# A change to a kernel

A Trainium2 kernel in Tile for eight cores. Each change is traced through the code before it is run; then its result is given, and at the end why.

## The inputs

From the reference program:

~~~python
kernel_name = 'mk_recurrent_d1_jaxref_r8_79795c'
~~~

The reference program's inputs, by name, type and shape, before any split over the cores:

~~~text
L0_attn_X: bfloat16 [8, 512, 128]
L0_attn_W_KQV: bfloat16 [384, 128]
L0_attn_W_O: bfloat16 [128, 128]
L0_ffn_norm_scale: bfloat16 [128]
L0_ffn_gate_w: bfloat16 [128, 8]
L0_ffn_gate_b: bfloat16 [8]
L0_ffn_mlp1_w: bfloat16 [8, 128, 512]
L0_ffn_mlp1_b: bfloat16 [8, 512]
L0_ffn_mlp2_w: bfloat16 [8, 256, 128]
L0_ffn_mlp2_b: bfloat16 [8, 128]
~~~

## The kernel

This version passes the check below.

~~~python
from contextlib import ExitStack
import numpy as np
import ml_dtypes
import concourse.bass as bass
from concourse import libnrt, mybir
BF = mybir.dt.bfloat16
F32 = mybir.dt.float32
ACT = mybir.ActivationFunctionType
ALU = mybir.AluOpType
ENG = mybir.EngineType
NH, DH, S, D, E = 16, 8, 512, 128, 8
ALPHA, LIMIT, EPS = 1.702, 7.0, 1e-5
SILU_CAP = ALPHA * LIMIT / (1.0 + float(np.exp(-ALPHA * LIMIT)))
def input_shard_spec():
    return {"L0_attn_X": (("core_a", "core_b", "hbm"), None, None)}
def _tables():
    bf = ml_dtypes.bfloat16
    p = np.arange(128)
    inv = 1.0 / 10000.0 ** (2.0 * ((p % DH) // 2) / DH)
    ang = inv[:, None] * np.arange(S)[None, :]
    sgn = np.where(p % 2 == 0, -1.0, 1.0)[:, None]
    rot = np.concatenate([np.cos(ang), sgn * np.sin(ang)], axis=1).astype(bf)
    qpos = (2 * np.arange(64)[None, :] + np.arange(2)[:, None]).reshape(1, 128)
    causal = np.where(qpos < p[:, None], -1e30, 0.0)
    idm = np.concatenate([np.eye(128), np.eye(128)[p ^ 1], causal], axis=1).astype(bf)
    iota = np.tile(np.arange(8, dtype=np.float32), (128, 1))
    hm = ((p[:, None] // DH) % 4 == np.arange(4)[None, :]).astype(np.float32)
    return rot, idm, np.concatenate([iota, hm], axis=1).astype(np.float32)
def bview(t, offset, dims):
    a = t[:] if not isinstance(t, bass.AP) else t
    return bass.AP(a.tensor, a.offset + offset, [list(a.ap[0])] + [list(d) for d in dims])
def kernel(tc, ins, outs):
    nc = tc.nc
    X = ins["L0_attn_X"]
    out = outs[0]
    rot_np, idm_np, io_np = _tables()
    rot_d = nc.inline_tensor(rot_np, name="tab_rot")
    idm_d = nc.inline_tensor(idm_np, name="tab_idm")
    io_d = nc.inline_tensor(io_np, name="tab_io")
    wt_d = nc.dram_tensor("wt_scratch", [8, S], BF)
    with (
        tc.sbuf_pool(name="sb", bufs=1) as sb,
        tc.sbuf_pool(name="wk", bufs=3) as wk,
        tc.psum_pool(name="ps", bufs=2) as ps,
        ExitStack() as late,
        tc.manual_schedule(engines={ENG.PE, ENG.Activation, ENG.DVE, ENG.Pool}),
    ):
        x = sb.tile([128, 4, D], BF, name="x")
        nc.sync.dma_start(out=x[:].rearrange("p (h j) d -> p h (j d)", h=2),
                          in_=X[0].rearrange("(h p j) d -> p h (j d)", h=2, j=2))
        idt = sb.tile([128, 384], BF, name="idt")
        nc.scalar.dma_start(out=idt[:], in_=idm_d[:, :])
        ident = idt[:, 0:128]
        nsc = sb.tile([128, 1], BF, name="nsc")
        nc.gpsimd.dma_start(out=nsc[:], in_=ins["L0_ffn_norm_scale"][:].unsqueeze(1))
        gw = sb.tile([128, E], BF, name="gw")
        nc.gpsimd.dma_start(out=gw[:], in_=ins["L0_ffn_gate_w"][:, :])
        b1 = sb.tile([128, E, 4], BF, name="b1")
        nc.gpsimd.dma_start(out=b1[:], in_=ins["L0_ffn_mlp1_b"][:, :].rearrange("e (p k) -> p e k", k=4))
        gb = sb.tile([128, E], BF, name="gb")
        nc.gpsimd.dma_start(out=gb[:], in_=ins["L0_ffn_gate_b"][:].partition_broadcast(128))
        io = sb.tile([128, 12], F32, name="io")
        nc.gpsimd.dma_start(out=io[:], in_=io_d[:, :])
        b2r = sb.tile([8, D], BF, name="b2r")
        nc.gpsimd.dma_start(out=b2r[:], in_=ins["L0_ffn_mlp2_b"][:, :])
        w1 = sb.tile([128, E, 512], BF, name="w1")
        def load_w1(e0, e1):
            nc.sync.dma_start(out=w1[:, e0:e1, :], in_=ins["L0_ffn_mlp1_w"][e0:e1].rearrange("e d f -> d e f"))
        wkqv = sb.tile([128, 3, D], BF, name="wkqv")
        nc.sync.dma_start(out=wkqv[:], in_=ins["L0_attn_W_KQV"][:, :].rearrange("(c e) d -> e c d", e=128))
        load_w1(0, 2)
        wo = sb.tile([128, D], BF, name="wo")
        nc.sync.dma_start(out=wo[:], in_=ins["L0_attn_W_O"][:, :])
        rot = sb.tile([128, 2 * S], BF, name="rot")
        nc.sync.dma_start(out=rot[:], in_=rot_d[:, :])
        C, Sn = rot[:, 0:S], rot[:, S:2 * S]
        load_w1(2, 5)
        load_w1(5, 8)
        w2 = sb.tile([128, E, 2, D], BF, name="w2")
        nc.sync.dma_start(out=w2[:], in_=ins["L0_ffn_mlp2_w"][:, :, :].rearrange("e (p c) d -> p e c d", c=2))
        warm = sb.tile([128, 1], F32, name="warm")
        nc.vector.memset(warm[:], 1.0)
        nc.scalar.activation(warm[:], warm[:], ACT.Sqrt)
        dummy = sb.tile([128, S], BF, name="dummy")
        nc.vector.memset(dummy[:], 0.0)
        every = sb.tile([128, 2, 8, 2 * D], BF, name="every")
        nc.vector.memset(every[:], 0.0)
        wpad = sb.tile([128, 4, 128], BF, name="wpad")
        nc.gpsimd.memset(wpad[:], 0.0)
        NPZ = 8
        pzs = [sb.tile([128, 4, 256], BF, name=f"pz{i}") for i in range(NPZ)]
        b2p = sb.tile([128, D], BF, name="b2p")
        st = sb.tile([128, 4, 6], F32, name="st")
        mv = sb.tile([128, 4, 2], F32, name="mv")
        for t in range(4):
            nc.vector.bn_stats(st[:, t, :], x[:, t, :])
        for t in range(4):
            nc.vector.bn_aggr(mv[:, t, :], st[:, t, :])
        mean, var = mv[:, :, 0], mv[:, :, 1]
        ve = sb.tile([128, 2, 4], F32, name="ve")
        s8 = sb.tile([128, 2, 4], F32, name="s8")
        r8 = sb.tile([128, 2, 4], F32, name="r8")
        nm1 = sb.tile([128, 4], F32, name="nm1")
        nc.vector.tensor_scalar(ve[:, 0, :], var, EPS, None, ALU.add)
        nc.vector.tensor_scalar(ve[:, 1, :], var, 1.0 + EPS, EPS * EPS, ALU.mult, ALU.add)
        nc.scalar.activation(s8[:], ve[:], ACT.Sqrt)
        nc.scalar.activation(warm[:], warm[:], ACT.Silu)
        ns32 = sb.tile([128, 1], F32, name="ns32")
        nc.scalar.copy(ns32[:], nsc[:])
        nc.vector.reciprocal(r8[:], s8[:])
        r1 = r8[:, 0, :]
        nc.vector.scalar_tensor_tensor(nm1[:], mean, -1.0, r1, ALU.mult, ALU.mult)
        xn = sb.tile([128, 4, D], BF, name="xn")
        zt = sb.tile([128, 4, D], BF, name="zt")
        for t in range(4):
            nc.vector.tensor_scalar(zt[:, t, :], x[:, t, :], mv[:, t, 0:1], r8[:, 1, t:t + 1], ALU.subtract, ALU.mult)
        for t in range(4):
            nc.scalar.activation(xn[:, t, :], x[:, t, :], ACT.Identity, scale=r1[:, t:t + 1], bias=nm1[:, t:t + 1])
        b1g = sb.tile([128, E, 2], F32, name="b1g")
        b1l = sb.tile([128, E, 2], F32, name="b1l")
        b1v = b1[:].rearrange("p e (c two) -> p e c two", two=2)
        nc.scalar.mul(b1g[:], b1v[:, :, :, 0], ALPHA)
        tT = sb.tile([128, S], BF, name="tT")
        xnT = sb.tile([128, S], BF, name="xnT")
        wT = sb.tile([128, 6, 128], BF, name="wT")
        wTp = sb.tile([128, S], BF, name="wTp")
        wB = sb.tile([128, E, S], BF, name="wB")
        sl = sb.tile([128, E, 2, S], BF, name="sl")
        kr = sb.tile([128, S], BF, name="kr")
        qr = sb.tile([128, S], BF, name="qr")
        vx = sb.tile([128, 4, NH, DH + 1], BF, name="vx")
        qm = sb.tile([128, 4, S], BF, name="qm")
        kmh = sb.tile([128, 4, S], BF, name="kmh")
        def w1s(e, c, lin):
            return bview(w1, e * 512 + 2 * c + lin, [[4, 128]])
        gts = {}
        def glu_mm(e):
            g = gts[e] = ps.tile([128, 2, S], F32, tag="s", name="g")
            for c in range(2):
                nc.tensor.matmul(g[:, c, :], lhsT=w1s(e, c, 0), rhs=tT[:], start=True, stop=True)
        def silu(e):
            for c in range(2):
                nc.scalar.activation(sl[:, e, c, :], gts[e][:, c, :], ACT.Silu, scale=ALPHA, bias=b1g[:, e, c:c + 1])
        def silu_gate(e):
            glu_mm(e)
            silu(e)
        with tc.psum_pool(name="pm", bufs=4) as pm:
            def mtile(shape, dt=F32):
                return pm.tile(shape, dt, tag="m", name="m")
            pt = mtile([128, S])
            for _ in range(10):
                nc.tensor.matmul(pt[:], lhsT=dummy[:, 0:128], rhs=dummy[:], start=True, stop=True)
            pa = mtile([128, 4, 128])
            for c in range(2):
                nc.tensor.matmul(pa[:, 2 * c:2 * c + 2, :], lhsT=wkqv[:, c, :], rhs=idt[:, 0:256], start=True, stop=True)
            pb_ = mtile([128, 2, 128], BF)
            nc.tensor.transpose(pb_[:, 0, :], wkqv[:, 2, :], ident)
            nc.tensor.transpose(pb_[:, 1, :], wo[:], ident)
            nc.gpsimd.tensor_scalar(b1l[:], b1v[:, :, :, 1], 1.0, None, ALU.add)
            nc.gpsimd.memset(vx[:], 1.0)
            nc.gpsimd.memset(qm[:], 0.0)
            nc.gpsimd.memset(b2p[:], 0.0)
            nc.gpsimd.tensor_scalar(b2p[0:8, :], b2r[:], ALPHA, None, ALU.mult)
            for pz in pzs:
                nc.gpsimd.memset(pz[:, :, 0:64], 0.0)
            pt = mtile([128, S], BF)
            for t in range(4):
                nc.tensor.transpose(pt[:, t * 128:(t + 1) * 128], zt[:, t, :], ident)
            nc.vector.tensor_scalar(tT[:], pt[:], ns32[:], None, ALU.mult)
            nc.vector.tensor_copy(wT[:, 0:4, :], pa[:])
            nc.vector.tensor_copy(wT[:, 4:6, :], pb_[:])
            lg_p = mtile([128, 4, E])
            for t in range(4):
                nc.tensor.matmul(lg_p[:, t, :], lhsT=tT[:, t * 128:(t + 1) * 128], rhs=gw[:], start=True, stop=True)
            glu_mm(0)
            glu_mm(1)
            silu(0)
            lg = sb.tile([128, 4, E], F32, name="lg")
            nc.vector.tensor_tensor(lg[:], lg_p[:], gb[:].unsqueeze(1).to_broadcast([128, 4, E]), ALU.add)
            mx = sb.tile([128, 4, 8], F32, name="mx")
            mi = sb.tile([128, 4, 8], mybir.dt.uint32, name="mi")
            mif = sb.tile([128, 4, 8], F32, name="mif")
            for t in range(4):
                nc.vector.max(mx[:, t, :], lg[:, t, :])
            for t in range(4):
                nc.vector.max_index(mi[:, t, :], mx[:, t, :], lg[:, t, :])
            dv = sb.tile([128, 4], F32, name="dv")
            pk = sb.tile([128, 2, 4], F32, name="pk")
            nc.vector.tensor_tensor(dv[:], mx[:, :, 0], mx[:, :, 1], ALU.subtract)
            nc.vector.tensor_copy(mif[:], mi[:])
            th = sb.tile([128, 4], F32, name="th")
            nc.scalar.activation(th[:], dv[:], ACT.Tanh, scale=0.5)
            silu(1)
            pt = mtile([128, S])
            for t in range(4):
                nc.tensor.matmul(bview(pt, (t // 2) * 256 + t % 2, [[2, 128]]), lhsT=xn[:, t, :], rhs=ident,
                                 start=True, stop=True, skip_group_check=True)
            nc.vector.tensor_copy(xnT[:], pt[:])
            iob = io[:, 0:8].unsqueeze(1).to_broadcast([128, 4, 8])
            eqs = [sb.tile([128, 4, 8], F32, name=f"eq{k}") for k in range(2)]
            for k in range(2):
                nc.vector.tensor_tensor(eqs[k][:], iob, mif[:, :, k:k + 1].to_broadcast([128, 4, 8]), ALU.is_equal)
            for k in range(2):
                nc.vector.tensor_scalar(pk[:, k, :], th[:], (0.5 - k) / ALPHA, 0.5 / ALPHA, ALU.mult, ALU.add)
            for k in range(2):
                nc.vector.tensor_tensor(eqs[k][:], eqs[k][:], pk[:, k, :].unsqueeze(2).to_broadcast([128, 4, 8]), ALU.mult)
            nc.vector.tensor_tensor(wpad[:, :, 0:8], eqs[0][:], eqs[1][:], ALU.add)
            def rot_mm(ci):
                p1 = mtile([128, S])
                nc.tensor.matmul(p1[:], lhsT=wT[:, 2 * ci, :], rhs=xnT[:], start=True, stop=True)
                p2 = mtile([128, S])
                nc.tensor.matmul(p2[:], lhsT=wT[:, 2 * ci + 1, :], rhs=xnT[:], start=True, stop=True)
                return p1, p2
            def rot_mul(ps12):
                t1 = wk.tile([128, S], BF, name="rp1")
                nc.vector.tensor_tensor(t1[:], ps12[0][:], C, ALU.mult)
                t2 = wk.tile([128, S], BF, name="rp2")
                nc.vector.tensor_tensor(t2[:], ps12[1][:], Sn, ALU.mult)
                return t1, t2
            def kmask(eng, j):
                eng.tensor_scalar(kmh[:, j, :], kr[:], io[:, 8 + j:9 + j], None, ALU.mult)
            kps = rot_mm(0)
            glu_mm(2)
            silu(2)
            qps = rot_mm(1)
            kt = rot_mul(kps)
            nc.gpsimd.tensor_tensor(kr[:], kt[0][:], kt[1][:], ALU.add)
            pt = mtile([128, S], BF)
            for t in range(4):
                nc.tensor.transpose(pt[:, t * 128:(t + 1) * 128], wpad[:, t, :], ident)
            nc.vector.tensor_copy(wTp[:], pt[:])
            nc.sync.dma_start(out=wt_d[:, :], in_=wTp[0:8, :])
            nc.sync.dma_start(out=wB[:, 0:2, :], in_=wt_d[0:2, :].partition_broadcast(128))
            nc.sync.dma_start(out=wB[:, 2:8, :], in_=wt_d[2:8, :].partition_broadcast(128))
            silu_gate(3)
            qt = rot_mul(qps)
            nc.gpsimd.tensor_tensor(qr[:], qt[0][:], qt[1][:], ALU.add)
            kmask(nc.vector, 0)
            for g in range(4):
                nc.gpsimd.tensor_copy(qm[32 * g:32 * g + 32, g, :], qr[32 * g:32 * g + 32, :])
            kmask(nc.gpsimd, 1)
            pv = mtile([128, 4, D])
            for t in range(4):
                nc.tensor.matmul(pv[:, t, :], lhsT=xnT[:, t * 128:(t + 1) * 128], rhs=wT[:, 4, :], start=True, stop=True)
            silu_gate(4)
            silu_gate(5)
            nc.scalar.copy(vx[:, :, :, 0:DH], pv[:].rearrange("p t (h d) -> p t h d", d=DH))
        pl = late.enter_context(tc.psum_pool(name="pl", bufs=2, reuse_waits="tile"))
        py = late.enter_context(tc.psum_pool(name="py", bufs=1, reuse_waits="tile"))
        y_p = py.tile([128, 4, D], F32, tag="y", name="y_p")
        mine = sb.tile([128, 4, D], BF, name="mine")
        att = sb.tile([128, 4, D], BF, name="att")
        gate = sb.tile([128, 4, D], F32, name="gate")
        z = sb.tile([128, 4, D], F32, name="z")
        tz = sb.tile([128, 4, D], F32, name="tz")
        rsc = float(DH) ** -0.5
        lcs, scs, acts, pbs, sps, ops = {}, {}, {}, {}, {}, {}
        def ltile(shape, dt=F32):
            return pl.tile(shape, dt, tag="l", name="l")
        def lin(e):
            lc = wk.tile([128, 2, S], BF, name="lc")
            for c in range(2):
                l = ltile([128, S])
                nc.tensor.matmul(l[:], lhsT=w1s(e, c, 1), rhs=tT[:], start=True, stop=True)
                nc.vector.tensor_tensor(lc[:, c, :], l[:], b1l[:, e, c:c + 1].to_broadcast([128, S]), ALU.add)
            lcs[e] = lc
        def glu(e):
            lc = lcs[e]
            sc = wk.tile([128, 2, S], BF, name="sc")
            nc.vector.tensor_scalar(sc[:], sl[:, e], SILU_CAP, None, ALU.min)
            nc.vector.tensor_scalar(lc[:], lc[:], LIMIT + 1.0, 1.0 - LIMIT, ALU.min, ALU.max)
            nc.vector.tensor_tensor(sc[:], sc[:], wB[:, e, :].unsqueeze(1).to_broadcast([128, 2, S]), ALU.mult)
            scs[e] = sc
        def product(e, eng):
            act = wk.tile([128, 2, S], BF, name="act")
            eng.tensor_tensor(act[:], lcs[e][:], scs[e][:], ALU.mult)
            acts[e] = act
        def second(e):
            act = acts[e]
            for t in (2, 3, 0, 1):
                for c in range(2):
                    nc.tensor.matmul(y_p[:, t, :], lhsT=act[:, c, t * 128:(t + 1) * 128], rhs=w2[:, e, c, :],
                                     start=(e == 0 and t == 2 and c == 0), stop=(e == E - 1 and c == 1),
                                     skip_group_check=True)
        def second_bias():
            for t in range(4):
                nc.tensor.matmul(y_p[:, t, :], lhsT=wTp[:, t * 128:(t + 1) * 128], rhs=b2p[:], start=False, stop=False,
                                 skip_group_check=True)
        def ffn_gate(half):
            r = slice(2 * half, 2 * half + 2)
            nc.vector.tensor_tensor(z[:, r, :], y_p[:, r, :], xn[:, r, :], ALU.add)
            nc.scalar.activation(tz[:, r, :], z[:, r, :], ACT.Tanh, scale=0.5)
        def ffn_gate2(half):
            r = slice(2 * half, 2 * half + 2)
            nc.vector.scalar_tensor_tensor(gate[:, r, :], tz[:, r, :], 1.0, z[:, r, :], ALU.add, ALU.mult)
        def heads(u):
            j, g = u // 2, 2 * (u % 2)
            return (4 * g + j, 4 * g + 4 + j)
        def scores(u, half, diag, mask_on_pe):
            sp = ps.tile([128, 2, S], F32, tag="s", name="sp")
            def mm(hh, h, kb, p0, n, off, jst, start):
                nc.tensor.matmul(bview(sp, hh * S + off, [[jst, 2], [1, n]]),
                                 lhsT=kmh[:, h % 4, kb * 128:(kb + 1) * 128],
                                 rhs=bview(qm, (h // 4) * S + 256 * half + 2 * p0, [[1, 2], [2, n]]),
                                 start=start, stop=True, skip_group_check=True)
            for hh, h in enumerate(heads(u)):
                if diag:
                    mm(hh, h, 2 * half, 0, 128, 128, 256, True)
                    mm(hh, h, 2 * half + 1, 64, 64, 64, 256, False)
                    if mask_on_pe:
                        nc.tensor.matmul(bview(sp, hh * S + 64, [[64, 2], [256, 2], [1, 64]]), lhsT=ident,
                                         rhs=bview(idt, 256, [[0, 2], [64, 2], [1, 64]]),
                                         start=False, stop=True, skip_group_check=True)
                else:
                    mm(hh, h, 0, 0, 128, 0, 128, True)
                    mm(hh, h, 1, 0, 128, 256, 128, False)
            if diag:
                pb = pzs[npz[0] % NPZ]
                npz[0] += 1
                nc.scalar.activation(pb[:, :, 64:256], bview(sp, 64, [[256, 4], [1, 192]]), ACT.Exp, scale=rsc)
            else:
                pb = wk.tile([128, 2, S], BF, name="pb", bufs=4)
                nc.scalar.activation(pb[:], sp[:], ACT.Exp, scale=rsc)
            pbs[u, half, diag] = pb
        npz = [0]
        def pool_mask(u, half):
            v = bview(pbs[u, half, True], 64, [[512, 2], [256, 2], [64, 2], [1, 64]])
            nc.gpsimd.affine_select(out=v, in_=v, pattern=[[0, 2], [1, 2], [0, 2], [2, 64]], base=0,
                                    channel_multiplier=-1, compare_op=ALU.is_ge, fill=0.0)
        def values(u, half, diag):
            first = half not in ops
            if first:
                ops[half] = py.tile([128, 2, NH, DH + 1], F32, tag="o", name="o_p")
            o_p, pb = ops[half], pbs[u, half, diag]
            for hh, h in enumerate(heads(u)):
                st = first and hh == 0
                for j in range(2):
                    if diag:
                        blocks = [(2 * half, 256 * j + 128), (2 * half + 1, 256 * j)]
                    else:
                        blocks = [(0, 128 * j), (1, 256 + 128 * j)]
                    for i, (kb, off) in enumerate(blocks):
                        nc.tensor.matmul(o_p[:, j, h, :], lhsT=bview(pb, hh * S + off, [[1, 128]]),
                                         rhs=vx[:, kb, h, :], start=st, stop=False,
                                         skip_group_check=True)
                        st = False
        sums = {}
        def out_norm(half):
            o_p = ops[half]
            rc = wk.tile([128, 2, NH], F32, name="rc")
            nc.vector.reciprocal(rc[:], o_p[:, :, :, DH])
            a = att[:, 2 * half:2 * half + 2, :].rearrange("p t (h d) -> p t h d", d=DH)
            for t in range(2):
                nc.vector.tensor_tensor(a[:, t], o_p[:, t, :, 0:DH],
                                        rc[:, t, :].unsqueeze(2).to_broadcast([128, NH, DH]), ALU.mult)
        def out_proj(half):
            at_p = ltile([128, 2, 128], BF)
            for t in range(2):
                nc.tensor.transpose(at_p[:, t, :], att[:, 2 * half + t, :], ident)
            aT = wk.tile([128, 2, 128], BF, name="aT")
            nc.vector.tensor_copy(aT[:], at_p[:])
            s_p = ltile([128, 2, D])
            for t in range(2):
                nc.tensor.matmul(s_p[:, t, :], lhsT=aT[:, t, :], rhs=wT[:, 5, :], start=True, stop=True)
            sums[half] = s_p
        def out_gate(half):
            r = slice(2 * half, 2 * half + 2)
            sg = wk.tile([128, 2, D], F32, name="sg")
            nc.vector.tensor_tensor(sg[:], sums[half][:], gate[:, r, :], ALU.mult)
            nc.vector.scalar_tensor_tensor(mine[:, r, :], sg[:], 0.5, x[:, r, :], ALU.mult, ALU.add)
        ev = []
        def at(t, fn, *a):
            ev.append((t, len(ev), fn, a))
        T0 = 12.7
        for e in range(6, E):
            at(12.2 + 1.15 * (e - 5), silu_gate, e)
        at(16.6, kmask, nc.gpsimd, 2)
        at(19.5, kmask, nc.gpsimd, 3)
        d = T0
        for e in range(E):
            on_dve = e in (0, 6, 7)
            at(d - 0.3, lin, e)
            at(d + 1.2, glu, e)
            d += 2.37
            at(d, product, e, nc.vector if on_dve else nc.gpsimd)
            at(d + (1.8 if on_dve else 4.4), second, e)
            d += 0.6 if on_dve else 0
        at(24, second_bias)
        units = []
        for u in range(8):
            units += [(u, 1, True, 0.70), (u, 1, False, 0.905)]
        units += [(u, 0, True, 0.70) for u in range(8)]
        t = 18.0
        for i, (u, half, diag, dur) in enumerate(units):
            on_pool = diag and (u < 6 if half else u < 4)
            at(t - 0.9, scores, u, half, diag, not on_pool)
            if on_pool:
                at(t + dur, pool_mask, u, half)
            at(t + dur + (3.2 if on_pool else 0.4), values, u, half, diag)
            t += dur
            if i == 15:
                at(t + 0.6, out_norm, 1)
                at(t + 2.5, out_proj, 1)
        t_moe = d + 2.4
        at(t + 0.6, out_norm, 0)
        at(t_moe - 0.01, ffn_gate, 1)
        at(t_moe, ffn_gate, 0)
        at(t + 0.61, out_proj, 0)
        at(t_moe + 0.9, ffn_gate2, 1)
        at(t_moe + 1.0, ffn_gate2, 0)
        at(t_moe + 1.1, out_gate, 1)
        at(t + 1.4, out_gate, 0)
        for _, _, fn, a in sorted(ev, key=lambda r: r[:2]):
            fn(*a)
        outv = out[:, :, :].rearrange("b (h p j) d -> p h b (j d)", h=2, j=2)
        with tc.collective(replica_groups=[list(range(8))], shared_outs=[every[:]], sems=2) as cc:
            for half in (1, 0):
                sem = cc.sems[half]
                part = mine[:, 2 * half:2 * half + 2, :].rearrange("p j d -> p (j d)")
                for arm in tc.SwitchCoreId([ENG.Pool], n=128):
                    rank = arm.logical % 8
                    phys = [libnrt.logical_to_physical_core_id(arm.logical - rank + r, 0) for r in range(8)]
                    masks = [libnrt.get_dma_mask_from_physical(p, phys[0]) for p in phys]
                    if rank:
                        cc.remote_dma(every[:, half, rank, :], part, remote_sem=sem,
                                      pid=phys[0] % 8, routing_id=arm.pa.rid, dma_engine_mask=masks[rank])
                    else:
                        cc.wait_entry_barrier(synchronizes=[])
                        cc.wait_inc(sem, sum(bin(m).count("1") for m in masks[1:]), acquire=[every[:, half, 1:8, :]])
                nc.sync.dma_start(out=outv[:, half, 0, :], in_=part)
                nc.sync.dma_start(out=outv[:, half, 1:8, :], in_=every[:, half, 1:8, :])
~~~

## The check

Each version is built for the chip and then run in the instruction-level simulator with its race detector on. The run must end, and the outputs must be finite and agree with the reference within bounds. A version can fail by a data race, a semaphore race, a deadlock, NaN or inf, wrong values, a read of memory that it has not written, or a refusal by the build. The simulator fills memory that was never written with NaN and refuses most reads of bytes that still belong to an earlier tile. Tile gives a tile its slot at its first write; tiles of one tag take their slots in the order in which the code first writes them, while other ready work may be reordered; a deadlock over slots is found when the kernel is built. The race detector takes semaphore waits and drains, with what follows from them, as order. Queue order serves between TensorE's matmuls and transposes, except in the row-tile case below; on another engine it does not order a compute instruction's write after an earlier compute instruction's read, whatever the distance. It also counts as data races, when nothing orders them, two engines on one PSUM bank and 32-partition quadrant, reads included; two matmuls from different row tiles of one tiling mode into one bank and quadrant; and two Pool instructions in which different Q7 cores both read or both write the same 16 partitions, the cores being counted from each operand's start partition. A wait on an engine's compute instruction covers its earlier compute instructions. Most reads of SBUF or PSUM bytes last written under another tensor's name are refused, padding included.

## Change 1, to the kernel above

~~~diff
--- before.py
+++ after.py
@@ -60,7 +60,7 @@
         gb = sb.tile([128, E], BF, name="gb")
         nc.gpsimd.dma_start(out=gb[:], in_=ins["L0_ffn_gate_b"][:].partition_broadcast(128))
         io = sb.tile([128, 12], F32, name="io")
-        nc.gpsimd.dma_start(out=io[:], in_=io_d[:, :])
+        nc.scalar.dma_start(out=io[:], in_=io_d[:, :])
         b2r = sb.tile([8, D], BF, name="b2r")
         nc.gpsimd.dma_start(out=b2r[:], in_=ins["L0_ffn_mlp2_b"][:, :])
         w1 = sb.tile([128, E, 512], BF, name="w1")
@@ -144,6 +144,13 @@
         def silu_gate(e):
             glu_mm(e)
             silu(e)
+        lcs = {}
+        def lin(e, tile_of):
+            lc = lcs[e] = wk.tile([128, 2, S], BF, name="lc")
+            for c in range(2):
+                l = tile_of([128, S])
+                nc.tensor.matmul(l[:], lhsT=w1s(e, c, 1), rhs=tT[:], start=True, stop=True)
+                nc.vector.tensor_tensor(lc[:, c, :], l[:], b1l[:, e, c:c + 1].to_broadcast([128, S]), ALU.add)
         with tc.psum_pool(name="pm", bufs=4) as pm:
             def mtile(shape, dt=F32):
                 return pm.tile(shape, dt, tag="m", name="m")
@@ -211,20 +218,17 @@
                 p2 = mtile([128, S])
                 nc.tensor.matmul(p2[:], lhsT=wT[:, 2 * ci + 1, :], rhs=xnT[:], start=True, stop=True)
                 return p1, p2
-            def rot_mul(ps12):
-                t1 = wk.tile([128, S], BF, name="rp1")
-                nc.vector.tensor_tensor(t1[:], ps12[0][:], C, ALU.mult)
-                t2 = wk.tile([128, S], BF, name="rp2")
-                nc.vector.tensor_tensor(t2[:], ps12[1][:], Sn, ALU.mult)
-                return t1, t2
+            def rot_mul(ps12, i):
+                t = wk.tile([128, S], BF, name=f"rp{i}")
+                nc.vector.tensor_tensor(t[:], ps12[i][:], (C, Sn)[i], ALU.mult)
+                return t
             def kmask(eng, j):
                 eng.tensor_scalar(kmh[:, j, :], kr[:], io[:, 8 + j:9 + j], None, ALU.mult)
             kps = rot_mm(0)
-            glu_mm(2)
-            silu(2)
+            silu_gate(2)
             qps = rot_mm(1)
-            kt = rot_mul(kps)
-            nc.gpsimd.tensor_tensor(kr[:], kt[0][:], kt[1][:], ALU.add)
+            silu_gate(3)
+            t1 = rot_mul(kps, 0)
             pt = mtile([128, S], BF)
             for t in range(4):
                 nc.tensor.transpose(pt[:, t * 128:(t + 1) * 128], wpad[:, t, :], ident)
@@ -232,9 +236,11 @@
             nc.sync.dma_start(out=wt_d[:, :], in_=wTp[0:8, :])
             nc.sync.dma_start(out=wB[:, 0:2, :], in_=wt_d[0:2, :].partition_broadcast(128))
             nc.sync.dma_start(out=wB[:, 2:8, :], in_=wt_d[2:8, :].partition_broadcast(128))
-            silu_gate(3)
-            qt = rot_mul(qps)
-            nc.gpsimd.tensor_tensor(qr[:], qt[0][:], qt[1][:], ALU.add)
+            t2 = rot_mul(kps, 1)
+            nc.gpsimd.tensor_tensor(kr[:], t1[:], t2[:], ALU.add)
+            t1 = rot_mul(qps, 0)
+            t2 = rot_mul(qps, 1)
+            nc.gpsimd.tensor_tensor(qr[:], t1[:], t2[:], ALU.add)
             kmask(nc.vector, 0)
             for g in range(4):
                 nc.gpsimd.tensor_copy(qm[32 * g:32 * g + 32, g, :], qr[32 * g:32 * g + 32, :])
@@ -242,7 +248,9 @@
             pv = mtile([128, 4, D])
             for t in range(4):
                 nc.tensor.matmul(pv[:, t, :], lhsT=xnT[:, t * 128:(t + 1) * 128], rhs=wT[:, 4, :], start=True, stop=True)
+            lin(0, mtile)
             silu_gate(4)
+            lin(1, mtile)
             silu_gate(5)
             nc.scalar.copy(vx[:, :, :, 0:DH], pv[:].rearrange("p t (h d) -> p t h d", d=DH))
         pl = late.enter_context(tc.psum_pool(name="pl", bufs=2, reuse_waits="tile"))
@@ -254,16 +262,9 @@
         z = sb.tile([128, 4, D], F32, name="z")
         tz = sb.tile([128, 4, D], F32, name="tz")
         rsc = float(DH) ** -0.5
-        lcs, scs, acts, pbs, sps, ops = {}, {}, {}, {}, {}, {}
+        scs, acts, pbs, ops = {}, {}, {}, {}
         def ltile(shape, dt=F32):
             return pl.tile(shape, dt, tag="l", name="l")
-        def lin(e):
-            lc = wk.tile([128, 2, S], BF, name="lc")
-            for c in range(2):
-                l = ltile([128, S])
-                nc.tensor.matmul(l[:], lhsT=w1s(e, c, 1), rhs=tT[:], start=True, stop=True)
-                nc.vector.tensor_tensor(lc[:, c, :], l[:], b1l[:, e, c:c + 1].to_broadcast([128, S]), ALU.add)
-            lcs[e] = lc
         def glu(e):
             lc = lcs[e]
             sc = wk.tile([128, 2, S], BF, name="sc")
@@ -371,44 +372,44 @@
         ev = []
         def at(t, fn, *a):
             ev.append((t, len(ev), fn, a))
-        T0 = 12.7
         for e in range(6, E):
             at(12.2 + 1.15 * (e - 5), silu_gate, e)
-        at(16.6, kmask, nc.gpsimd, 2)
-        at(19.5, kmask, nc.gpsimd, 3)
-        d = T0
+        at(17.0, kmask, nc.gpsimd, 2)
+        at(20.0, kmask, nc.gpsimd, 3)
+        d = 15.2
         for e in range(E):
             on_dve = e in (0, 6, 7)
-            at(d - 0.3, lin, e)
-            at(d + 1.2, glu, e)
-            d += 2.37
-            at(d, product, e, nc.vector if on_dve else nc.gpsimd)
-            at(d + (1.8 if on_dve else 4.4), second, e)
-            d += 0.6 if on_dve else 0
+            at(d, glu, e)
+            at(d + 1.3, product, e, nc.vector if on_dve else nc.gpsimd)
+            at(d + (3.4 if on_dve else 6.0), second, e)
+            d += 1.9 if on_dve else 1.3
+            if e + 2 < E:
+                at(d - 0.5, lin, e + 2, ltile)
+                d += 1.25
         at(24, second_bias)
         units = []
         for u in range(8):
-            units += [(u, 1, True, 0.70), (u, 1, False, 0.905)]
-        units += [(u, 0, True, 0.70) for u in range(8)]
-        t = 18.0
+            units += [(u, 1, True, 0.72), (u, 1, False, 0.93)]
+        units += [(u, 0, True, 0.72) for u in range(8)]
+        t = 19.6
         for i, (u, half, diag, dur) in enumerate(units):
-            on_pool = diag and (u < 6 if half else u < 4)
+            on_pool = diag and u < (6 if half else 4)
             at(t - 0.9, scores, u, half, diag, not on_pool)
             if on_pool:
                 at(t + dur, pool_mask, u, half)
-            at(t + dur + (3.2 if on_pool else 0.4), values, u, half, diag)
+            at(t + dur + (3.0 if on_pool else 0.4), values, u, half, diag)
             t += dur
             if i == 15:
                 at(t + 0.6, out_norm, 1)
                 at(t + 2.5, out_proj, 1)
-        t_moe = d + 2.4
-        at(t + 0.6, out_norm, 0)
-        at(t_moe - 0.01, ffn_gate, 1)
-        at(t_moe, ffn_gate, 0)
-        at(t + 0.61, out_proj, 0)
+        t_moe = d + 2.2
+        at(t_moe, ffn_gate, 1)
+        at(t_moe + 0.01, ffn_gate, 0)
         at(t_moe + 0.9, ffn_gate2, 1)
         at(t_moe + 1.0, ffn_gate2, 0)
         at(t_moe + 1.1, out_gate, 1)
+        at(t + 0.6, out_norm, 0)
+        at(t + 0.61, out_proj, 0)
         at(t + 1.4, out_gate, 0)
         for _, _, fn, a in sorted(ev, key=lambda r: r[:2]):
             fn(*a)
~~~

### Trace

1. The hunks in order.
 - `io` load moves from the gpsimd queue to the scalar queue.
 - `lin(e, tile_of)` is defined early and creates `lcs`. It writes an `lc` tile of `wk` (bufs=3) and two one-bank PSUM tiles from `tile_of`.
 - `rot_mul(ps12, i)` makes one product, with names rp0/rp1 instead of rp1/rp2.
 - `silu_gate(3)` moves before the wpad transposes (tag "s", bufs=2). `rot_mul(kps, 0)` stays before them; `rot_mul(kps, 1)` goes after the `wTp` copy and the DMAs.
 - `lin(0, mtile)` and `lin(1, mtile)` enter the `pm` block (tag "m", bufs=4).
 - The old `lin`, `sps` and `T0` go; the event times of kmask, glu, product, second, lin, scores and the tail change.

2. `io`. `nc.scalar.dma_start(out=io[:], in_=io_d[:, :])` copies F32 to F32, so it has no cast. The Trainium skill's DMA page ties only cast and accumulate to GpSimd, so the ACT queue is legal. `iob` and `kmask` read `io` by the same name, and Tile tracks that write.

3. Are names in order? `lcs` exists before `lin` and is read in `glu` and `product`. `sps` and `T0` have no other use. `t` inside `rot_mul` is local, so the loop `for t in range(4)` does not disturb `t1`. `mtile` is used only inside its pool. `b1l` is written by Pool before `lin(0)`. These close.

4. Can tag "m" run out of slots? Tiles by first write: m0 warm-up, m1 `pa`, m2 `pb_`, m3 zt transposes, m4 `lg_p`, m5 the xn tile, m6/m7 `kps`, m8/m9 `qps`, m10 wpad transposes, m11 `pv`, m12–m15 the two `lin` calls. At m10 the four slots hold m6–m9. m10 needs one free: `t1 = rot_mul(kps, 0)` reads m6 and stands before the transposes in code, so DVE frees m6 without waiting on m10. Had both halves of `kps` been delayed, this would be a cycle; one is not.
 Next, m11 takes the slot that the `wTp` copy frees, m12 that of `rot_mul(kps, 1)`, m13 and m14 those of the two `qps` products. m15 takes m12's after its DVE add. `pv` stays held until the ACT copy to `vx`, which costs one slot only. All releasing reads precede the waiting writes in code.

5. Could the engines still wait in a ring there? DVE order: `t1`, `wTp` copy, `t2`, both q products, `kmask(nc.vector, 0)`, then lin adds. The kmask waits for Pool's `kr`, which needs only `t1`, `t2`. PE order: `glu_mm(3)`, transposes, `pv`, lin 0, glu 4, lin 1, glu 5. `glu_mm(3)` needs the "s" slot of gate 1, freed by `silu(1)` on ACT after `th`, which needs `dv` from earlier DVE work. Every edge points backward in code order.

6. Tiles rp0/rp1: one for k, one for q in each tag, bufs=3, so the Pool adds read live data. Pool order remains kr add, qr add, four `qm` copies, `kmask(1)`; no new pairing of different Q7 cores on the same partitions appears.

7. Bank handover: `pl` (2) and `py` (y, o) take the banks of `pm`. `y_p` is 4·128·4 = 2048 bytes and `o_p` 2·16·9·4 = 1152 bytes, one bank each. Their first writes wait for the lin adds or the `vx` copy, all issued earlier.

8. The expert timeline, by hand. e=0: glu 15.2, product 16.5 on DVE, second 18.6, lin(2) 16.6, next d=18.35. e=1: glu 18.35, product 19.65, second 24.35, lin(3) 19.15. e=2: 20.9, 22.2, 26.9, lin(4) 21.7. e=3: 23.45, 24.75, 29.45, lin(5) 24.25. e=4: 26.0, 27.3, 32.0, lin(6) 26.8. e=5: 28.55, 29.85, 34.55, lin(7) 29.35. e=6: 31.1, 32.4, 34.5. e=7: 33.0, 34.3, 36.4; d ends 34.9, `t_moe` = 37.1.

9. Slots of `wk`. `lc`: lin(3) at 19.15 needs lc 0 done at 16.5; lin(4) at 21.7 needs product 1 at 19.65; lin(7) at 29.35 needs product 4 at 27.3. `act`: product 4 at 27.3 follows second 1 at 24.35; product 5 at 29.85 follows second 2 at 26.9; product 6 at 32.4 follows 29.45; product 7 at 34.3 follows 32.0. No tile is needed before its release is traced.

10. Does second(6) at 34.5 before second(5) at 34.55 hurt? Only second(0), first at 18.6, carries start=True, and the last, at 36.4, precedes `ffn_gate` at 37.1. By the PSUM page of the Trainium skill a matmul without `first_mm` adds where the bit is set and overwrites where it is clear, so order inside the sum is free. `second_bias` at 24 follows second(0).

11. Attention. Half 1 units start at 19.6, 1.65 per u, end at 32.8. Values: the first is (0, off-diagonal) at 21.65, then diag u=0 at 23.32; the late ones are u=5 diag 31.57, u=7 diag 32.27, u=7 off 33.2. `out_norm(1)` is at 33.4, after all. Tag "o" has bufs=1: half 0's first write, values at 36.52, follows 33.4. Half 0 ends at 38.56; its last values are 38.68 (u=3) and 38.96 (u=7), before `out_norm(0)` at 39.16.
 `pzs` is reused after eight diagonals: half 0 u=0 scores at 31.9 follow values at 23.32, and u=7 scores at 36.94 follow 32.27. `kmask` 2 at 17.0 and 3 at 20.0 precede u=4 scores at 25.3 and u=6 scores.

12. Tag "l" tail: `out_proj(1)` at 35.3 after lin(7); its `s_p` stays until `out_gate(1)` at 38.2, and `out_proj(0)` at 39.17 comes later, so two slots suffice. `ffn_gate2` at 38.0 and 38.1 writes `gate` before `out_gate` at 38.2 and 39.96.

13. Weighing: no fault was found. The riskiest new access is the wpad transpose tile taking a fifth "m" slot, closed by `t1 = rot_mul(kps, 0)` standing before it. The forecast is that the version passes.

Verdict before the run: it passes the check (chance of passing: 91 in 100).

### Result

The version passed the check.

## Why change 1 passed

A near version read memory that it had not written, or went out of bounds:

~~~text
concourse.bass_interp.WorkerFailure: Worker process crashed during simulation: 1 (exit code 1), 2 (exit code 1), 3 (exit code 1), 4 (exit code 1), 5 (exit code 1), 6 (exit code 1), 7 (exit code 1), 8 (exit code 1)
Worker 1 raised RuntimeError: Attempt to read data for psum tensor o_p_847 (id: 64) accessed memory that's potentially conflicting with
- o_p_450 (line 334, id: 34)
(The other workers' errors are in this exception's `raised`, and on stderr.)
~~~

From that version to this one:

~~~diff
--- before.py
+++ after.py
@@ -394,5 +394,5 @@
         t = 19.6
         for i, (u, half, diag, dur) in enumerate(units):
-            on_pool = diag and u < 6
+            on_pool = diag and u < (6 if half else 4)
             at(t - 0.9, scores, u, half, diag, not on_pool)
             if on_pool:
~~~

`out_norm(0)` must come after the last `values` call that writes half 0's `o_p`. The event times alone fix this order. Half 0 ends at 32.8 + 8·0.72 = 38.56, so `at(t + 0.6, out_norm, 0)` stands at 39.16. The Pool-masked units with u=0 to 3 issue values 3.0 after their end, u=3 last, at 38.68. Those from u=4 issue 0.4 after, u=7 last, at 38.96. The line that keeps it right is `on_pool = diag and u < (6 if half else 4)`.

With the near version's `diag and u < 6`, half 0's u=4 and u=5 move from 36.80 and 37.52 to 39.40 and 40.12, behind `out_norm(0)`. Their head columns of the new `o_p` are then read before any matmul writes them, while the single slot of tag "o" still holds half 1's bytes. The message names exactly that: `o_p_847` conflicting with `o_p_450`. The message names only the tiles; the reader follows from the code, where `out_norm` reads `o_p`, and half 0's `values` matmuls write its columns or add only to columns that they have already written. The deciding rule, a refused read of bytes that still belong to an earlier tile, is stated under "The check".

On a chip. No chip run of this version is shown, and a pass in the simulator leaves that open.

The trace in hindsight. The forecast was right. Step 11 decided it: it lists half 0's last values at 38.68 (u=3) and 38.96 (u=7) "before `out_norm(0)` at 39.16", and the recount agrees, a margin of 0.20. Step 13 ranks the wpad tile as the riskiest access and leaves this margin out, although the near version broke there. Step 4's doubt over a fifth "m" slot and step 5's over a ring of waits are settled by the build and the run.

To carry over. When a change retimes an event list that is sorted into program order, recompute for each half the latest `values` time over both delay branches and compare it with that half's `out_norm`. Tile orders only what the code emits, so a reader emitted before its writer is not ordered behind it, and where the bytes still belong to the slot's earlier tile it reads those.
